# A change to a kernel

A Trainium2 kernel in Tile for eight cores. Each change is traced through the code before it is run; then its result is given, and at the end why.

## The inputs

From the reference program:

~~~python
kernel_name = 'mk_adaln_d1_jaxref_r4_ea2fef'
~~~

The reference program's inputs, by name, type and shape, before any split over the cores:

~~~text
L0_attn_x: bfloat16 [8, 512, 256]
L0_attn_ln_gamma: bfloat16 [256]
L0_attn_ln_beta: bfloat16 [256]
L0_attn_W_in: bfloat16 [1024, 256]
L0_attn_conv_w: bfloat16 [512, 1, 4]
L0_attn_conv_b: bfloat16 [512]
L0_attn_W_out: bfloat16 [256, 512]
L0_attn_A: bfloat16 [16, 16]
L0_attn_Bm: bfloat16 [16, 512]
L0_attn_Cm: bfloat16 [16, 512]
L0_ffn_w1: bfloat16 [8, 256, 1024]
L0_ffn_b1: bfloat16 [8, 1024]
L0_ffn_w2: bfloat16 [8, 1024, 256]
L0_ffn_b2: bfloat16 [8, 256]
L0_ffn_wr: bfloat16 [256, 8]
L0_ffn_br: bfloat16 [8]
L0_c: bfloat16 [8, 256]
L0_wmod: bfloat16 [256, 1536]
~~~

## The kernel

This version passes the check below.

~~~python
import concourse.bass as bass
import concourse.tile as tile
from concourse import mybir
from concourse.libnrt import PhysicalAddress, get_dma_mask_from_physical, logical_to_physical_core_id
from concourse.kernels.custom_comms.operand import DstId, remote_transfer
BF = mybir.dt.bfloat16
FH = mybir.dt.float16
F32 = mybir.dt.float32
I32 = mybir.dt.int32
U32 = mybir.dt.uint32
ET = mybir.EngineType
OP = mybir.AluOpType
AF = mybir.ActivationFunctionType
AX = mybir.AxisListType
EPS = 1e-5
KEEP = set("""slr b1T x2 xh fin ident identh onesH iota_h pcol gsb mT c1T gT gb2 vals slot P gate pcol_i vec ot_0 ot_1""".split()) | {
    f"w{m}_{e}" for m in (1, 2) for e in range(8)}
CORES = ("core_a", "core_b", "hbm")
def input_shard_spec():
    return {
        "L0_attn_x": (CORES, None, None),
        "L0_c": (CORES, None),
    }
def kernel(tc, ins, outs):
    nc = tc.nc
    x_d, c_d, wmod_d = ins["L0_attn_x"], ins["L0_c"], ins["L0_wmod"]
    win_d, wout_d = ins["L0_attn_W_in"], ins["L0_attn_W_out"]
    w1_d, w2_d = ins["L0_ffn_w1"], ins["L0_ffn_w2"]
    from contextlib import ExitStack
    with ExitStack() as ctx:
        cp = ctx.enter_context(tc.tile_pool(name="cp", bufs=1))
        every = cp.tile([128, 4, 8, 256], BF, name="every")
        actx = ExitStack()
        cur = {"p": cp}
        def T(name, shape, dt=F32):
            return (cp if name in KEEP else cur["p"]).tile(shape, dt, name=name)
        cur["p"] = actx.enter_context(tc.tile_pool(name="ap", bufs=1))
        wp = actx.enter_context(tc.tile_pool(name="wp", bufs=2))
        c_row = T("c_row", [1, 256], BF)
        nc.sync.dma_start(out=c_row[:], in_=c_d[:, :])
        x = T("x", [128, 4, 256], BF)
        x_v = x_d[0, :, :].rearrange("(j p) d -> p j d", p=128)
        for j in (0, 2):
            nc.sync.dma_start(out=x[:, j:j + 2, :], in_=x_v[:, j:j + 2, :])
        wmod = T("wmod", [128, 2, 1536], BF)
        wmod_v = wmod_d[:, :].rearrange("(k p) n -> p k n", p=128)
        nc.sync.dma_start(out=wmod[:, :, 0:512], in_=wmod_v[:, :, 0:512])
        win = T("win", [128, 8, 256], BF)
        win_v = win_d[:, :].rearrange("(h p q) d -> p h q d", h=2, p=128)
        nc.sync.dma_start(out=win[:, 0:4, :], in_=win_v[:, 0])
        nc.sync.dma_start(out=win[:, 4:8, :], in_=win_v[:, 1])
        bm = T("bm", [16, 512], BF)
        nc.sync.dma_start(out=bm[:], in_=ins["L0_attn_Bm"][:, :])
        nc.sync.dma_start(out=wmod[:, :, 512:1536], in_=wmod_v[:, :, 512:1536])
        wout = T("wout", [128, 2, 512], BF)
        nc.sync.dma_start(out=wout[:], in_=wout_d[:, :].rearrange("(k p) i -> p k i", p=128))
        a_nat = T("a_nat", [16, 16], BF)
        convw = T("convw", [128, 4, 4], BF)
        vrow = T("vrow", [20, 128], BF)
        nc.sync.dma_start(out=vrow[16:18, :], in_=ins["L0_attn_ln_gamma"][:].rearrange("(k d) -> k d", k=2))
        nc.sync.dma_start(out=vrow[18:20, :], in_=ins["L0_attn_ln_beta"][:].rearrange("(k d) -> k d", k=2))
        nc.sync.dma_start(out=vrow[0:16, :], in_=ins["L0_ffn_b2"][:, :].rearrange("e (k d) -> (e k) d", k=2))
        wr = T("wr", [128, 2, 8], BF)
        nc.sync.dma_start(out=wr[:], in_=ins["L0_ffn_wr"][:, :].rearrange("(k p) e -> p k e", p=128))
        cm = T("cm", [128, 512], BF)
        convb_h = T("convb_h", [128, 4], BF)
        nc.sync.dma_start(out=convb_h[:], in_=ins["L0_attn_conv_b"][:].rearrange("(p q) -> p q", p=128))
        b1h = T("b1h", [8, 1024], BF)
        nc.sync.dma_start(out=b1h[:], in_=ins["L0_ffn_b1"][:, :])
        br = T("br", [1, 8], BF)
        nc.sync.dma_start(out=br[:], in_=ins["L0_ffn_br"][:].rearrange("(o e) -> o e", o=1))
        W1 = [T(f"w1_{e}", [128, 2, 1024], BF) for e in range(8)]
        W2 = [T(f"w2_{e}", [128, 8, 256], BF) for e in range(8)]
        for e in range(8):
            nc.sync.dma_start(out=W1[e][:], in_=w1_d[e, :, :].rearrange("(k p) i -> p k i", p=128))
            nc.sync.dma_start(out=W2[e][:], in_=w2_d[e, :, :].rearrange("(i p) d -> p i d", p=128))
        man = ctx.enter_context(tc.manual_schedule(engines={ET.PE, ET.DVE, ET.Activation, ET.Pool}))
        onesb = T("onesb", [128, 128], BF)
        nc.vector.memset(onesb[:], 1.0)
        onesf = T("onesf", [128, 128])
        nc.vector.memset(onesf[:], 1.0)
        o128 = T("o128", [128, 128], BF)
        nc.vector.memset(o128[:], 1.0 / 128.0)
        warm = T("warm", [1, 8])
        nc.scalar.activation(warm[:], onesf[0:1, 0:8], AF.Silu)
        ident = T("ident", [128, 128], BF)
        nc.gpsimd.affine_select(out=ident[:], in_=onesb[:], pattern=[[-1, 128]], compare_op=OP.is_equal,
                                fill=0.0, base=0, channel_multiplier=1)
        nc.gpsimd.dma_start(out=a_nat[:], in_=ins["L0_attn_A"][:, :])
        nc.gpsimd.dma_start(out=convw[:], in_=ins["L0_attn_conv_w"][:, :, :].rearrange("(p q) o k -> p q (o k)", p=128))
        sel = T("sel", [128, 128])
        nc.gpsimd.affine_select(out=sel[:], in_=onesf[:], pattern=[[1, 128]], compare_op=OP.is_equal,
                                fill=0.0, base=-112, channel_multiplier=-1)
        pw_all = T("pw", [128, 9, 32])
        pw = [pw_all[:, k, :] for k in range(9)]
        mrow, m8row, m64row = T("mrow", [128, 144]), T("m8row", [128, 128]), T("m64row", [128, 112])
        btl = T("btl", [128, 256])
        xp = T("xp", [128, 4, 516], BF)
        c3 = T("c3", [128, 8], BF)
        zbt = T("zbt", [128, 2, 240], BF)
        z2 = T("z2", [128, 240], BF)
        hcar = T("hcar", [128, 8, 8], BF)
        state = T("state", [128, 64, 8], BF)
        mrow_b, m8row_b = T("mrow_b", [128, 144], BF), T("m8row_b", [128, 128], BF)
        for t_ in (pw_all[:], cm[:], mrow[:], m8row[:], m64row[:]):
            nc.vector.memset(t_, 0.0)
        for r_ in (mrow, m8row, m64row):
            nc.vector.tensor_copy(r_[0:16, 0:16], ident[0:16, 0:16])
        nc.gpsimd.dma_start(out=cm[0:16, :], in_=ins["L0_attn_Cm"][:, :])
        for t_ in (btl[:], state[:], hcar[:], mrow_b[:], m8row_b[:], xp[:, :, 0:3], c3[:], zbt[:, :, 0:112], z2[:, 0:112]):
            nc.vector.memset(t_, 0.0)
        xnT = T("xnT", [128, 2, 512], BF)
        yT = T("yT", [128, 4, 512], BF)
        x2 = T("x2", [128, 4, 256])
        xh = T("xh", [128, 4, 256], BF)
        modbc = T("modbc", [128, 3, 256])
        fin = T("fin", [128, 4, 256], BF)
        vec = T("vec", [128, 20])
        gam, bet = vec[:, 16:18], vec[:, 18:20]
        def rstd_of(var, name, between=()):
            between = list(between)
            def gap():
                if between:
                    between.pop(0)()
            n = var.shape[-1]
            ve, yi, t, r = T(name + "v", [128, n]), T(name + "i", [128, n], I32), T(name + "t", [128, n]), T(name, [128, n])
            nc.vector.tensor_scalar_add(ve[:], var, EPS)
            gap()
            nc.vector.tensor_scalar(out=yi[:], in0=ve[:].bitcast(I32), scalar1=-0.5, scalar2=1597463007.0, op0=OP.mult, op1=OP.add)
            y = yi[:].bitcast(F32)
            gap()
            nc.vector.tensor_mul(t[:], y, y)
            gap()
            nc.vector.scalar_tensor_tensor(out=t[:], in0=t[:], scalar=0.6122585141758884, in1=ve[:], op0=OP.mult, op1=OP.mult)
            gap()
            nc.vector.scalar_tensor_tensor(out=t[:], in0=t[:], scalar=-2.0429872213244833, in1=t[:], op0=OP.add, op1=OP.mult)
            gap()
            nc.vector.scalar_tensor_tensor(out=r[:], in0=t[:], scalar=1.8759771596373278, in1=y, op0=OP.add, op1=OP.mult)
            while between:
                gap()
            return r
        def stats(dst, src):
            st = wp.tile([128, 6], F32, name="bnst", bufs=4)
            nc.vector.bn_stats(out=st[:], in_=src)
            return lambda: nc.vector.bn_aggr(out=dst, in_=st[:])
        def gatefix(out, g, name):
            sg, ab = T(name + "s", list(g.shape)), T(name + "a", list(g.shape))
            nc.vector.tensor_scalar(out=sg[:], in0=g, scalar1=0.0, scalar2=2.0, op0=OP.is_ge, op1=OP.mult)
            nc.vector.scalar_tensor_tensor(out=ab[:], in0=g, scalar=-1.0, in1=g, op0=OP.mult, op1=OP.max)
            nc.vector.tensor_scalar_max(ab[:], ab[:], 0.25)
            nc.vector.scalar_tensor_tensor(out=out, in0=sg[:], scalar=-1.0, in1=ab[:], op0=OP.add, op1=OP.mult)
        with tc.tile_pool(name="pa", bufs=1, space=bass.MemoryType.PSUM) as pa:
            def MM():
                return pa.tile([128, 512], F32, name="mm", bufs=8)
            def TR():
                return MM()[:].bitcast(BF)[:, 0:512]
            def SM():
                return MM()[:, 0:128]
            wps = MM()
            def spin(n, after=None):
                if after is not None:
                    nc.tensor.matmul(wps[0:4, 0:4], after, after, start=True, stop=True)
                for _ in range(n):
                    nc.tensor.matmul(wps[:], ident[:], ident[:].unsqueeze(1).broadcast_to([128, 4, 128]), start=True, stop=True)
            S = T("S", [128, 2, 128], BF)
            Sf = T("Sf", [128, 2])
            Sc = T("Sc", [128, 2, 2], BF)
            def power(k):
                ps = SM()
                nc.tensor.matmul(ps[0:16, 0:16], pw[k - 1][:, 16:32], pw[k - 1][:, 0:16], start=True, stop=True)
                nc.tensor.matmul(ps[0:16, 16:32], pw[k - 1][:, 0:16], pw[k - 1][:, 16:32], start=True, stop=True)
                nc.scalar.copy(pw[k][0:16, :], ps[0:16, 0:32])
            def modmm(o, c0, w, start=True):
                for k in range(2):
                    nc.tensor.matmul(o, S[:, k, :], wmod[:, k, c0:c0 + w], start=(start and k == 0), stop=(k == 1))
            def row(r, k, have, take):
                ps = SM()
                nc.tensor.matmul(ps[0:16, 0:take * 16], pw[k][:, 0:16], r[:, 0:take * 16], start=True, stop=True)
                return lambda: nc.scalar.copy(r[0:16, have * 16:(have + take) * 16], ps[0:16, 0:take * 16])
            winT = T("winT", [128, 2, 8, 128], BF)
            def wint(hh, k):
                ps = TR()
                for q in range(4):
                    nc.tensor.transpose(ps[:, q * 128:(q + 1) * 128], win[:, hh * 4 + q, k * 128:(k + 1) * 128], ident[:])
                return lambda: nc.scalar.copy(winT[:, k, hh * 4:hh * 4 + 4, :].rearrange("p q n -> p (q n)"), ps[:])
            xT = T("xT", [128, 2, 512], BF)
            def xtr(k):
                ps = TR()
                for j in range(4):
                    nc.tensor.transpose(ps[:, j * 128:(j + 1) * 128], x[:, j, k * 128:(k + 1) * 128], ident[:])
                return lambda: nc.scalar.copy(xT[:, k, :], ps[:])
            mv1, mv2, mv3 = T("mv1", [128, 4, 2]), T("mv2", [128, 4, 2]), T("mv3", [128, 4, 2])
            sa, ca1, ga = modbc[:, 0, :], modbc[:, 1, :], modbc[:, 2, :]
            diag = T("diag", [128, 16, 128], BF)
            convwf = T("convwf", [128, 16])
            def mkdiag(lo, hi):
                for i in range(lo, hi):
                    nc.gpsimd.tensor_scalar(out=diag[:, i, :], in0=ident[:], scalar1=convwf[:, i:i + 1], scalar2=None, op0=OP.mult)
            spin(3)
            psca, pssa = MM(), MM()
            psc_ = MM()
            for k in range(2):
                nc.tensor.matmul(psc_[:, k * 128:(k + 1) * 128], c_row[0:1, k * 128:(k + 1) * 128], onesb[0:1, 0:128],
                                 start=True, stop=True)
            psA = TR()
            nc.tensor.transpose(psA[0:16, 0:16], a_nat[:], ident[0:16, 0:16])
            nc.tensor.matmul(psca[:, 0:256], o128[:], onesb[:].unsqueeze(1).broadcast_to([128, 2, 128]), start=True, stop=False)
            nc.scalar.activation(S[:], psc_[:, 0:256].rearrange("p (k n) -> p k n", k=2), AF.Silu)
            nc.scalar.copy(pw[0][0:16, 0:16], a_nat[:])
            nc.scalar.copy(pw[0][0:16, 16:32], psA[0:16, 0:16])
            nc.scalar.activation(Sf[:], psc_[:, 0:256:128], AF.Silu)
            nc.gpsimd.tensor_copy(Sc[:, :, 0], Sf[:])
            nc.gpsimd.tensor_sub(Sc[:, :, 1], Sf[:], Sc[:, :, 0])
            nc.gpsimd.tensor_copy(convwf[:], convw[:].rearrange("p q k -> p (q k)"))
            mkdiag(0, 4)
            spin(1)
            modmm(psca[:, 0:256], 256, 256, start=False)
            power(1)
            nc.scalar.copy(ca1, psca[:, 0:256])
            nc.scalar.copy(mrow[0:16, 16:32], pw[0][0:16, 16:32])
            modmm(pssa[:, 0:256], 0, 256)
            power(2)
            nc.scalar.copy(sa, pssa[:, 0:256])
            xt0 = xtr(0)
            ag = [stats(mv1[:, j, :], x[:, j, :]) for j in range(4)]
            for f in ag:
                f()
            v = T("v", [128, 4, 256])
            h = T("h", [128, 4, 256], BF)
            nb1 = T("nb1", [128, 4])
            def vmul(j):
                nc.vector.scalar_tensor_tensor(out=v[:, j, :], in0=x[:, j, :], scalar=mv1[:, j, 0:1], in1=ca1,
                                               op0=OP.subtract, op1=OP.mult)
            def hadd(j):
                nc.vector.scalar_tensor_tensor(out=h[:, j, :], in0=v[:, j, :], scalar=rs1[:, j:j + 1], in1=sa,
                                               op0=OP.mult, op1=OP.add)
            idle = lambda: None
            rs1 = rstd_of(mv1[:, :, 1], "rs1", [idle, idle, lambda: vmul(0), idle, lambda: vmul(1)])
            nc.vector.scalar_tensor_tensor(out=nb1[:], in0=mv1[:, :, 0], scalar=-1.0, in1=rs1[:], op0=OP.mult, op1=OP.mult)
            power(3)
            r1 = row(mrow, 1, 2, 2)
            r1()
            xt1 = xtr(1)
            xt0()
            nc.scalar.copy(m8row[0:16, 16:32], pw[3][0:16, 16:32])
            nc.scalar.activation(v[:, 3, :], x[:, 3, :], AF.Identity, bias=nb1[:, 3:4], scale=rs1[:, 3:4])
            power(4)
            r2 = row(mrow, 2, 4, 4)
            r2()
            xt1()
            nc.gpsimd.tensor_mul(v[:, 3, :], v[:, 3, :], ca1)
            nc.gpsimd.tensor_add(h[:, 3, :], v[:, 3, :], sa)
            mkdiag(4, 8)
            w00 = wint(0, 0)
            spin(1)
            power(5)
            r3 = row(mrow, 3, 8, 1)
            r8a = row(m8row, 4, 2, 2)
            r3()
            r8a()
            w00()
            hadd(0)
            vmul(2)
            hadd(1)
            ag0 = stats(mv2[:, 0, :], h[:, 0, :])
            hadd(2)
            ag1 = stats(mv2[:, 1, :], h[:, 1, :])
            ag2 = stats(mv2[:, 2, :], h[:, 2, :])
            ag0()
            ag1()
            ag3 = stats(mv2[:, 3, :], h[:, 3, :])
            ag2()
            ag3()
            rs2 = rstd_of(mv2[:, :, 1], "rs2")
            nb2 = T("nb2", [128, 4])
            nc.vector.scalar_tensor_tensor(out=nb2[:, 3:4], in0=mv2[:, 3, 0:1], scalar=-1.0, in1=rs2[:, 3:4], op0=OP.mult, op1=OP.mult)
            hn = T("hn", [128, 4, 256], BF)
            for j in range(3):
                nc.vector.tensor_scalar(out=hn[:, j, :], in0=h[:, j, :], scalar1=mv2[:, j, 0:1], scalar2=rs2[:, j:j + 1],
                                        op0=OP.subtract, op1=OP.mult)
            w01 = wint(0, 1)
            spin(1)
            power(6)
            r8b = row(m8row, 5, 4, 4)
            nc.scalar.copy(m64row[0:16, 16:32], pw[6][0:16, 16:32])
            r8b()
            w01()
            w10 = wint(1, 0)
            spin(1)
            power(7)
            w10()
            w11 = wint(1, 1)
            psv = TR()
            nc.tensor.transpose(psv[:, 0:20], vrow[0:20, :], ident[0:20, 0:20])
            bmT = T("bmT", [128, 4, 16], BF)
            psb = TR()
            for q in range(4):
                nc.tensor.transpose(psb[:, q * 16:(q + 1) * 16], bm[:, q:512:4], ident[0:16, 0:16])
            power(8)
            nc.scalar.copy(vec[:], psv[:, 0:20])
            nc.scalar.copy(bmT[:].rearrange("p q s -> p (q s)"), psb[:, 0:64])
            psg = MM()
            modmm(psg[:, 0:256], 512, 256)
            nc.scalar.activation(hn[:, 3, :], h[:, 3, :], AF.Identity, bias=nb2[:, 3:4], scale=rs2[:, 3:4])
            psb2 = MM()
            for q in range(4):
                nc.tensor.matmul(psb2[0:16, 0:256], bmT[:, q, :], win[:, q, :], start=(q == 0), stop=(q == 3))
            nc.scalar.copy(btl[0:16, :], psb2[0:16, 0:256])
            ra = row(m64row, 7, 2, 2)
            nc.scalar.copy(ga, psg[:, 0:256])
            psx = [TR(), TR()]
            for k in range(2):
                for j in range(4):
                    nc.tensor.transpose(psx[k][:, j * 128:(j + 1) * 128], hn[:, j, k * 128:(k + 1) * 128], ident[:])
            gaf = T("gaf", [128, 256])
            gw = T("gw", [128, 256])
            nc.vector.tensor_scalar(out=xnT[:, 0, :], in0=psx[0][:], scalar1=gam[:, 0:1], scalar2=bet[:, 0:1], op0=OP.mult, op1=OP.add)
            nc.scalar.activation(xnT[:, 1, :], psx[1][:], AF.Identity, bias=bet[:, 1:2], scale=gam[:, 1:2])
            zc = []
            for k in range(2):
                ps = SM()
                nc.tensor.matmul(ps[:, 0:128], btl[:, k * 128:(k + 1) * 128], mrow[:, 0:128], start=True, stop=True)
                zc.append(ps)
            ra()
            for k in range(2):
                nc.scalar.copy(zbt[:, k, 112:240], zc[k][:, 0:128])
            gatefix(gaf[:], ga, "gfr")
            def xproj(q):
                ps = MM()
                for k in range(2):
                    nc.tensor.matmul(ps[:], winT[:, k, q, :], xnT[:, k, :], start=(k == 0), stop=(k == 1))
                if q == 1:
                    nc.vector.tensor_copy(xp[:, q, 3:515], ps[:])
                else:
                    nc.scalar.copy(xp[:, q, 3:515], ps[:])
            tz = T("tz", [128, 4, 512], BF)
            xc = T("xc", [128, 4, 512], BF)
            convb = T("convb", [128, 4])
            def zproj(q):
                psz = MM()
                for k in range(2):
                    nc.tensor.matmul(psz[:], winT[:, k, 4 + q, :], xnT[:, k, :], start=(k == 0), stop=(k == 1))
                nc.scalar.activation(tz[:, q, :], psz[:], AF.Tanh, scale=0.5)
            def conv(q):
                psc = MM()
                for tap in range(4):
                    nc.tensor.matmul(psc[:], diag[:, q * 4 + tap, :], xp[:, q, tap:tap + 512], start=(tap == 0), stop=(tap == 3))
                nc.scalar.activation(xc[:, q, :], psc[:], AF.Silu, bias=convb[:, q:q + 1])
            def dconv(q):
                tp = [wp.tile([128, 512], BF, name=f"tp{i}", bufs=2) for i in range(4)]
                def taps():
                    for tap in range(4):
                        nc.vector.tensor_scalar(out=tp[tap][:], in0=xp[:, q, tap:tap + 512],
                                                scalar1=convwf[:, q * 4 + tap:q * 4 + tap + 1], scalar2=None, op0=OP.mult)
                def sums():
                    nc.vector.tensor_add(tp[0][:], tp[0][:], tp[1][:])
                    nc.vector.tensor_add(tp[2][:], tp[2][:], tp[3][:])
                    nc.vector.tensor_add(tp[0][:], tp[0][:], tp[2][:])
                return taps, sums, lambda: nc.scalar.activation(xc[:, q, :], tp[0][:], AF.Silu, bias=convb[:, q:q + 1])
            xproj(0)
            xproj(1)
            rb = row(m64row, 8, 4, 3)
            rb()
            psT = SM()
            for c in range(12):
                for k in range(2):
                    nc.tensor.matmul(psT[:, c * 2:c * 2 + 2], wmod[:, k, c * 128:(c + 1) * 128], Sc[:, k, :], start=(k == 0), stop=(k == 1))
            s1 = T("s1", [128, 64], BF)
            ps = SM()
            n = 0
            for i in range(8):
                for k in range(2):
                    nc.tensor.matmul(ps[:, 0:64], zbt[:, k, (7 - i) * 16:(7 - i) * 16 + 128], xnT[:, k, i:512:8],
                                     start=(n == 0), stop=(n == 15))
                    n += 1
            nc.vector.tensor_copy(s1[:], ps[:, 0:64])
            nc.gpsimd.tensor_copy(mrow_b[0:16, :], mrow[0:16, :])
            nc.gpsimd.tensor_copy(m8row_b[0:16, :], m8row[0:16, :])
            xga_f = T("xga_f", [128, 4, 256])
            xga = T("xga", [128, 4, 256], BF)
            for j in range(4):
                nc.gpsimd.tensor_mul(xga_f[:, j, :], h[:, j, :], gaf[:])
                nc.gpsimd.tensor_add(xga[:, j, :], xga_f[:, j, :], x[:, j, :])
            nc.vector.tensor_copy(convb[:], convb_h[:])
            ps2 = SM()
            nc.tensor.matmul(ps2[:, 0:128], sel[:], m8row[:], start=True, stop=True)
            nc.scalar.copy(z2[:, 112:240], ps2[:, 0:128])
            w11()
            xproj(3)
            xproj(2)
            mT = T("mT", [128, 12])
            nc.vector.reduce_sum(mT[:], psT[:, 0:24].rearrange("p (c v) -> p c v", v=2), axis=AX.X)
            saT, sbT = mT[:, 0:2], mT[:, 6:8]
            c1T = T("c1T", [128, 2, 2])
            nc.vector.tensor_scalar_add(c1T[:], mT[:].rearrange("p (a b k) -> p a b k", a=2, b=3)[:, :, 1, :], 1.0)
            ca1T, cb1T = c1T[:, 0, :], c1T[:, 1, :]
            s2 = T("s2", [128, 8], BF)
            ps = SM()
            for i in range(8):
                nc.tensor.matmul(ps[:, 0:8], z2[:, (7 - i) * 16:(7 - i) * 16 + 128], s1[:, i:64:8], start=(i == 0), stop=(i == 7))
            nc.vector.tensor_copy(s2[:], ps[:, 0:8])
            t3, a3, c3_ = dconv(3)
            t2, a2, c2_ = dconv(2)
            t3()
            z3 = T("z3", [128, 112], BF)
            ps3 = SM()
            nc.tensor.matmul(ps3[:, 0:112], sel[:], m64row[:], start=True, stop=True)
            nc.scalar.copy(z3[:], ps3[:, 0:112])
            zproj(0)
            ps = SM()
            for k in range(7):
                nc.tensor.matmul(ps[0:16, k + 1:8], z3[:, k * 16:(k + 1) * 16], s2[:, 0:7 - k], start=(k == 0), stop=(k == 6),
                                 skip_group_check=True)
            nc.vector.tensor_copy(c3[0:16, 1:8], ps[0:16, 1:8])
            gT = T("gT", [128, 2, 2])
            gatefix(gT[:], mT[:].rearrange("p (a b k) -> p a b k", a=2, b=3)[:, :, 2, :], "gfc")
            gaT, gbT = gT[:, 0, :], gT[:, 1, :]
            a3()
            conv(0)
            c3_()
            ps = SM()
            for jc in range(1, 8):
                nc.tensor.matmul(ps[0:16, jc * 8:(jc + 1) * 8], ident[:, (jc - 1) * 16:jc * 16], s2[:], start=(jc == 1), stop=False,
                                 skip_group_check=True)
            for jc in range(8):
                nc.tensor.matmul(ps[0:16, jc * 8:(jc + 1) * 8], m8row_b[:, jc * 16:(jc + 1) * 16], c3[:], start=False, stop=True,
                                 skip_group_check=True)
            nc.vector.tensor_copy(hcar[0:16].rearrange("p c j -> p j c"), ps[0:16, 0:64].rearrange("p (j c) -> p j c", j=8))
            def bc8(v):
                return v.unsqueeze(2).broadcast_to([128, 2, 8])
            C = T("C", [128, 2, 32])
            wg, wg2 = T("wg", [128, 2, 8]), T("wg2", [128, 2, 8])
            rA, rG = T("rA", [128, 2, 2, 16], BF), T("rG", [128, 2, 2, 8], BF)
            brf = T("brf", [1, 8])
            kc = T("kc", [128, 4, 8])
            nc.vector.tensor_tensor(out=C[:, :, 0:8], in0=wr[:], in1=bc8(cb1T), op=OP.mult)
            nc.vector.tensor_tensor(out=C[:, :, 24:32], in0=wr[:], in1=bc8(sbT), op=OP.mult)
            nc.vector.tensor_tensor(out=wg[:], in0=C[:, :, 0:8], in1=bc8(gaT), op=OP.mult)
            nc.vector.tensor_copy(brf[:], br[:])
            nc.vector.tensor_tensor(out=C[:, :, 8:16], in0=wg[:], in1=bc8(ca1T), op=OP.mult)
            nc.vector.tensor_tensor(out=C[:, :, 16:24], in0=wg[:], in1=bc8(saT), op=OP.mult)
            nc.vector.tensor_scalar_mul(wg2[:], wg[:], 0.5)
            nc.vector.tensor_copy(rA[:, :, 0, :], C[:, :, 0:16])
            nc.vector.tensor_copy(rG[:, :, 0, :], wg2[:])
            nc.vector.tensor_sub(rA[:, :, 1, :], C[:, :, 0:16], rA[:, :, 0, :])
            nc.vector.tensor_sub(rG[:, :, 1, :], wg2[:], rG[:, :, 0, :])
            nc.vector.tensor_scalar_mul(gw[:], gaf[:], 0.5)
            t2()
            conv(1)
            zproj(1)
            ps = MM()
            for j in range(8):
                nc.tensor.matmul(ps[0:16, j * 64:(j + 1) * 64], ident[:, j * 16:(j + 1) * 16], s1[:], start=(j == 0), stop=False,
                                 skip_group_check=True)
            for j in range(8):
                nc.tensor.matmul(ps[0:16, j * 64:(j + 1) * 64], mrow_b[:, (j + 1) * 16:(j + 2) * 16],
                                 hcar[:].rearrange("p c j -> p (c j)"), start=False, stop=True, skip_group_check=True)
            nc.vector.tensor_copy(state[0:16].rearrange("p n j -> p j n"), ps[0:16, :].rearrange("p (j n) -> p j n", j=8))
            state_f = state[:].rearrange("p n j -> p (n j)")
            a2()
            c2_()
            def gate(q):
                psy = MM()
                nc.tensor.matmul(psy[:], ident[:], xc[:, q, :], start=True, stop=False)
                nc.tensor.matmul(psy[:], cm[:, q:512:4], state_f, start=False, stop=True)
                nc.vector.scalar_tensor_tensor(out=yT[:, q, :], in0=tz[:, q, :], scalar=1.0, in1=psy[:], op0=OP.add, op1=OP.mult)
            woutT = T("woutT", [128, 4, 256], BF)
            def woutt(k):
                ps = TR()
                for q in range(4):
                    nc.tensor.transpose(ps[:, q * 128:(q + 1) * 128], wout[:, k, q:512:4], ident[:])
                nc.vector.tensor_tensor(out=woutT[:, :, k * 128:(k + 1) * 128], in0=ps[:].rearrange("p (q n) -> p q n", q=4),
                                        in1=gw[:, k * 128:(k + 1) * 128].unsqueeze(1).broadcast_to([128, 4, 128]), op=OP.mult)
            zproj(3)
            woutt(0)
            zproj(2)
            woutt(1)
            nc.scalar.activation(warm[:], onesf[0:1, 0:8], AF.Gelu)
            psk = SM()
            for k in range(2):
                nc.tensor.matmul(psk[:, 0:32], onesf[:], C[:, k, :], start=(k == 0), stop=False)
            nc.tensor.matmul(psk[:, 24:32], onesf[0:1, :], brf[:], start=False, stop=True)
            nc.scalar.copy(kc[:].rearrange("p a e -> p (a e)"), psk[:, 0:32])
            csum, csp, cst, lb = [kc[:, i, :].unsqueeze(1).broadcast_to([128, 4, 8]) for i in range(4)]
            psw = SM()
            for q in range(4):
                for k in range(2):
                    nc.tensor.matmul(psw[:, q * 16:(q + 1) * 16], wout[:, k, q:512:4], rG[:, k].rearrange("p v e -> p (v e)"),
                                     start=(k == 0), stop=(k == 1))
            psX = SM()
            for j in range(4):
                for k in range(2):
                    nc.tensor.matmul(psX[:, j * 32:(j + 1) * 32], xT[:, k, j * 128:(j + 1) * 128], rA[:, k].rearrange("p v e -> p (v e)"),
                                     start=(k == 0), stop=(k == 1))
            gate(0)
            gate(1)
            ww, wwb = T("ww", [128, 4, 8]), T("wwb", [128, 4, 2, 8], BF)
            XW = T("XW", [128, 4, 16])
            nc.vector.reduce_sum(ww[:], psw[:, 0:64].rearrange("p (q v e) -> p q e v", q=4, v=2), axis=AX.X)
            nc.vector.reduce_sum(XW[:], psX[:].rearrange("p (j v e) -> p j e v", j=4, v=2), axis=AX.X)
            nc.vector.tensor_copy(wwb[:, :, 0, :], ww[:])
            nc.vector.tensor_sub(wwb[:, :, 1, :], ww[:], wwb[:, :, 0, :])
            gate(2)
            iota_h = T("iota_h", [128, 512], FH)
            iota_i = T("iota_i", [128, 512], I32)
            pcol_i = T("pcol_i", [128, 4], I32)
            nc.gpsimd.iota(iota_i[:], pattern=[[1, 512]], base=0, channel_multiplier=0)
            nc.gpsimd.iota(pcol_i[:], pattern=[[128, 4]], base=0, channel_multiplier=1)
            before = T("before", [128, 128], BF)
            nc.gpsimd.affine_select(out=before[:], in_=onesb[:], pattern=[[1, 128]], compare_op=OP.is_gt,
                                    fill=0.0, base=0, channel_multiplier=-1)
            iota8 = T("iota8", [128, 8])
            pcol = T("pcol", [128, 4])
            identh = T("identh", [128, 128], FH)
            onesH = T("onesH", [128, 128], FH)
            nc.gpsimd.tensor_copy(iota8[:], iota_i[:, 0:8])
            nc.gpsimd.tensor_copy(iota_h[:], iota_i[:])
            nc.gpsimd.tensor_copy(pcol[:], pcol_i[:])
            nc.gpsimd.tensor_copy(onesH[:], onesb[:])
            nc.gpsimd.tensor_copy(identh[:], ident[:])
            gb2 = T("gb2", [128, 8, 2])
            for dt_ in range(2):
                nc.gpsimd.tensor_scalar(out=gb2[:, :, dt_], in0=vec[:, dt_:16:2], scalar1=gbT[:, dt_:dt_ + 1], scalar2=None, op0=OP.mult)
            gsb = T("gsb", [128, 2, 1024], BF)
            nc.gpsimd.memset(gsb[:, :, 512:1024], 0.0)
            ots = [T(f"ot_{i}", [128, 2, 512], BF) for i in range(2)]
            for o in ots:
                nc.gpsimd.memset(o[:], 0.0)
            b1T = T("b1T", [128, 8, 8])
            psb1 = TR()
            for i in range(8):
                nc.tensor.transpose(psb1[:, i * 8:(i + 1) * 8], b1h[0:8, i * 128:(i + 1) * 128], ident[0:8, 0:8])
            nc.scalar.copy(b1T[:].rearrange("p i e -> p (i e)"), psb1[:, 0:64])
            def tok(v):
                return v.unsqueeze(2).broadcast_to([128, 4, 8])
            px = [MM(), MM()]
            psl = SM()
            pxj = [px[j // 2][:, (j % 2) * 256:(j % 2) * 256 + 256] for j in range(4)]
            def outp(j, q):
                nc.tensor.matmul(pxj[j], yT[:, q, j * 128:(j + 1) * 128], woutT[:, q, :], start=(q == 0 and j % 2 == 0), stop=False,
                                 skip_group_check=True)
                nc.tensor.matmul(psl[:, j * 16:(j + 1) * 16], yT[:, q, j * 128:(j + 1) * 128],
                                 wwb[:, q].rearrange("p v e -> p (v e)"), start=(q == 0 and j == 0), stop=(q == 3),
                                 skip_group_check=True)
            for q in range(2):
                for j in range(4):
                    outp(j, q)
            for j in range(4):
                nc.tensor.matmul(pxj[j], ident[:], xga[:, j, :], start=False, stop=False, skip_group_check=True)
            LA, Lt = T("LA", [128, 4, 8]), T("Lt", [128, 4, 8])
            nc.vector.tensor_tensor(out=LA[:], in0=csp, in1=tok(mv1[:, :, 0]), op=OP.mult)
            nc.vector.tensor_tensor(out=Lt[:], in0=XW[:, :, 0:8], in1=cst, op=OP.add)
            nc.vector.tensor_sub(LA[:], XW[:, :, 8:16], LA[:])
            nc.vector.tensor_tensor(out=LA[:], in0=LA[:], in1=tok(rs1[:]), op=OP.mult)
            nc.vector.tensor_add(LA[:], LA[:], Lt[:])
            gate(3)
            for j in range(4):
                outp(j, 2)
            for j in range(4):
                outp(j, 3)
            spin(2)
            ag = [stats(mv3[:, j, :], pxj[j]) for j in range(2)]
            nc.vector.reduce_sum(Lt[:], psl[:, 0:64].rearrange("p (j v e) -> p j e v", j=4, v=2), axis=AX.X)
            spin(2, Lt[:, 0, 0:4])
            ag += [stats(mv3[:, j, :], pxj[j]) for j in range(2, 4)]
            for f in ag:
                f()
            lg = T("lg", [128, 4, 8])
            Lm = T("Lm", [128, 4, 8])
            spin(3, mv3[:].rearrange("p j v -> p (j v)")[:, 0:4])
            rs3 = rstd_of(mv3[:, :, 1], "rs3", [
                lambda: nc.vector.tensor_add(LA[:], LA[:], Lt[:]),
                lambda: nc.vector.tensor_tensor(out=Lm[:], in0=csum, in1=tok(mv3[:, :, 0]), op=OP.mult),
                lambda: None,
                lambda: nc.vector.tensor_sub(LA[:], LA[:], Lm[:]),
            ])
            spin(1, rs3[:])
            nb3 = T("nb3", [128, 4])
            nc.vector.tensor_tensor(out=LA[:], in0=LA[:], in1=tok(rs3[:]), op=OP.mult)
            nc.vector.scalar_tensor_tensor(out=nb3[:], in0=mv3[:, :, 0], scalar=-1.0, in1=rs3[:], op0=OP.mult, op1=OP.mult)
            nc.vector.tensor_tensor(out=lg[:], in0=LA[:], in1=lb, op=OP.add)
            spin(2, lg[:, 0, 0:4])
            for j in range(4):
                nc.scalar.activation(xh[:, j, :], pxj[j], AF.Identity, bias=nb3[:, j:j + 1], scale=rs3[:, j:j + 1])
            for j in range(2):
                nc.scalar.copy(x2[:, 2 * j:2 * j + 2, :].rearrange("p a d -> p (a d)"), px[j][:])
            mx, ix = T("mx", [128, 4, 8]), T("ix", [128, 4, 8], U32)
            for j in range(4):
                nc.vector.max(mx[:, j, :], lg[:, j, :])
            for j in range(4):
                nc.vector.max_index(ix[:, j, :], mx[:, j, :], lg[:, j, :])
            gate_ = T("gate", [128, 4])
            nc.gpsimd.tensor_sub(gate_[:], mx[:, :, 0], mx[:, :, 1])
            nc.scalar.activation(gate_[:], gate_[:], AF.Tanh, scale=0.5)
            nc.gpsimd.tensor_scalar(out=gate_[:], in0=gate_[:], scalar1=0.5, scalar2=0.5, op0=OP.mult, op1=OP.add)
            oc = T("oc", [128, 4, 16], BF)
            i8b = iota8[:].unsqueeze(1).broadcast_to([128, 4, 8])
            ixb = ix[:, :, 0].unsqueeze(2).broadcast_to([128, 4, 8])
            nc.vector.tensor_tensor(out=oc[:, :, 0:8], in0=i8b, in1=ixb, op=OP.is_equal)
            nc.vector.tensor_tensor(out=oc[:, :, 8:16], in0=i8b, in1=ixb, op=OP.is_gt)
            psr, pst = SM(), SM()
            for i in range(4):
                nc.tensor.matmul(psr[:, 0:32], onesb[:], oc[:, i, 8:16].unsqueeze(1).broadcast_to([128, 4, 8]), start=(i == 0), stop=False,
                                 skip_group_check=True)
            for i in range(3):
                nc.tensor.matmul(psr[:, (i + 1) * 8:32], onesb[:], oc[:, i, 0:8].unsqueeze(1).broadcast_to([128, 3 - i, 8]),
                                 start=False, stop=False, skip_group_check=True)
            nc.tensor.matmul(psr[:, 0:32].rearrange("p (j e) -> p j e", j=4), before[:], oc[:, :, 0:8], start=False, stop=True,
                             skip_group_check=True)
            for j in range(4):
                nc.tensor.matmul(pst[:, 0:16], onesb[:], oc[:, j, :], start=(j == 0), stop=(j == 3))
            spin(2)
            sl3 = T("sl3", [128, 4, 8])
            nc.vector.tensor_mul(sl3[:], oc[:, :, 0:8], psr[:, 0:32].rearrange("p (j e) -> p j e", j=4))
            slot = T("slot", [128, 4])
            vals = T("vals", [1, 16], I32)
            slr = T("slr", [128, 512], FH)
            nc.vector.reduce_sum(slot[:], sl3[:], axis=AX.X)
            nc.vector.tensor_scalar_max(vals[:, 0:8], pst[0:1, 0:8], 1.0)
            nc.vector.tensor_copy(vals[:, 8:16], pst[0:1, 8:16])
            P = T("P", [128, 4, 512], BF)
            for j in range(4):
                nc.vector.tensor_scalar(out=P[:, j, :], in0=iota_h[:], scalar1=slot[:, j:j + 1], scalar2=None, op0=OP.is_equal)
            ds4 = T("ds4", [128, 4, 128], FH)
            for j in range(4):
                nc.vector.tensor_scalar(out=ds4[:, j, :], in0=identh[:], scalar1=slot[:, j:j + 1], scalar2=None, op0=OP.mult)
            why = "counts of 512 tokens computed on this core"
            def counts(eng, *shape):
                _, v = nc.values_load_multi_w_load_instructions(vals[0:1, 0:8], engines=[eng.engine], min_val=1, max_val=512,
                                                                skip_runtime_bounds_check_because=why)
                for e in range(8):
                    eng.move_shape([eng.shape_register(e)], [[(1, v[e]), *shape]])
            _, vb = nc.values_load_multi_w_load_instructions(vals[0:1, 8:16], engines=[ET.DVE], min_val=0, max_val=512,
                                                             skip_runtime_bounds_check_because=why)
            counts(nc.vector, (1, 1), (1, 1), (1, 1))
            counts(nc.scalar, (1, 1), (1, 1), (1, 1))
            pg = [MM(), MM()]
            for k in range(2):
                for j in range(4):
                    nc.tensor.matmul(pg[k][:], xh[:, j, k * 128:(k + 1) * 128], P[:, j, :], start=(j == 0), stop=(j == 3))
                if k == 0:
                    nc.vector.tensor_scalar(out=gsb[:, 0, 0:512], in0=pg[0][:], scalar1=cb1T[:, 0:1], scalar2=sbT[:, 0:1],
                                            op0=OP.mult, op1=OP.add)
                    pq = MM()
                    nc.tensor.matmul(pq[:], onesH[:], ds4[:].rearrange("p j n -> p (j n)"), start=True, stop=True)
                    nc.scalar.copy(slr[:], pq[:])
            counts(nc.tensor, (1, 1), (1, 1), (1, 1))
            nc.scalar.activation(gsb[:, 1, 0:256], pg[1][:, 0:256], AF.Identity, bias=sbT[:, 1:2], scale=cb1T[:, 1:2])
            nc.vector.tensor_scalar(out=gsb[:, 1, 256:512], in0=pg[1][:, 256:512], scalar1=cb1T[:, 1:2], scalar2=sbT[:, 1:2],
                                    op0=OP.mult, op1=OP.add)
        actx.close()
        cur["p"] = ctx.enter_context(tc.tile_pool(name="mp", bufs=1, reuse_waits="tile"))
        wp = ctx.enter_context(tc.tile_pool(name="wm", bufs=2, reuse_waits="tile"))
        OT = T("OT", [128, 2, 1024], BF)
        PT = T("PT", [128, 4, 512], BF)
        with tc.tile_pool(name="pm", bufs=1, space=bass.MemoryType.PSUM) as pm:
            def W(dt=F32):
                return pm.tile([128, 2, 512], F32, name="w", bufs=3)
            def Q():
                return pm.tile([128, 512], F32, name="q", bufs=2)
            hms, ges = {}, {}
            def window(e):
                ges[e] = wp.tile([128, 2, 512], BF, name="ge", bufs=3)
                nc.vector.tensor_copy(ges[e][:], gsb[:, :, bass.ds(vb[e], 512)])
            def up(e):
                g = ges.pop(e)
                r = nc.tensor.shape_register(e)
                ra = nc.scalar.shape_register(e)
                hm = wp.tile([128, 8, 512], BF, name="hm", bufs=2)
                hms[e] = hm
                for i2 in range(4):
                    ph = W()
                    for u_ in range(2):
                        i = i2 * 2 + u_
                        for k in range(2):
                            nc.tensor.matmul(ph[:, u_, :].shape_from_register(r), W1[e][:, k, i * 128:(i + 1) * 128],
                                             g[:, k, :].shape_from_register(r), start=(k == 0), stop=(k == 1))
                    for u_ in range(2):
                        i = i2 * 2 + u_
                        nc.scalar.activation(hm[:, i, :].shape_from_register(ra), ph[:, u_, :].shape_from_register(ra), AF.Gelu,
                                             bias=b1T[:, i, e:e + 1])
            def down(e):
                r = nc.tensor.shape_register(e)
                rv = nc.vector.shape_register(e)
                hm = hms.pop(e)
                po = [Q(), Q()]
                ot = ots[e % 2]
                for dt_ in range(2):
                    for i in range(8):
                        nc.tensor.matmul(po[dt_][:].shape_from_register(r), W2[e][:, i, dt_ * 128:(dt_ + 1) * 128],
                                         hm[:, i, :].shape_from_register(r), start=(i == 0), stop=(i == 7))
                for dt_ in range(2):
                    nc.vector.tensor_scalar(out=ot[:, dt_, :].shape_from_register(rv), in0=po[dt_][:].shape_from_register(rv),
                                            scalar1=gbT[:, dt_:dt_ + 1], scalar2=gb2[:, e, dt_:dt_ + 1], op0=OP.mult, op1=OP.add)
                nc.vector.tensor_copy(OT[:, :, bass.ds(vb[e], 512)], ot[:])
            ges[0] = gsb[:, :, 0:512]
            window(1)
            up(0)
            window(2)
            for e in range(1, 8):
                up(e)
                down(e - 1)
                if e + 2 < 8:
                    window(e + 2)
                if e in (1, 2, 3, 4):
                    s_ = e - 1
                    nc.vector.tensor_scalar(out=PT[:, s_, :], in0=slr[:], scalar1=pcol[:, s_:s_ + 1], scalar2=None, op0=OP.is_equal)
            down(7)
            O = T("O", [128, 4, 256], BF)
            for s_ in range(4):
                ps = W()[:, 0, :].bitcast(BF)
                for dt_ in range(2):
                    nc.tensor.transpose(ps[:, dt_ * 128:(dt_ + 1) * 128], OT[:, dt_, s_ * 128:(s_ + 1) * 128], ident[:])
                if s_ % 2:
                    nc.vector.tensor_copy(O[:, s_, :], ps[:, 0:256])
                else:
                    nc.scalar.copy(O[:, s_, :], ps[:, 0:256])
            for j in range(4):
                ps = W()[:, 0, :]
                for s_ in range(4):
                    nc.tensor.matmul(ps[:, 0:256], PT[:, s_, j * 128:(j + 1) * 128], O[:, s_, :], start=(s_ == 0), stop=(s_ == 3))
                nc.vector.scalar_tensor_tensor(out=fin[:, j, :], in0=ps[:, 0:256], scalar=gate_[:, j:j + 1], in1=x2[:, j, :],
                                               op0=OP.mult, op1=OP.add)
        o_v = outs[0][:, :, :].rearrange("b (j p) d -> p j b d", p=128)
        with tc.collective(replica_groups=[list(range(8))], shared_outs=[every[:]], sems=4) as cc:
            for arm in tc.SwitchCoreId([ET.Pool, ET.SP, ET.Activation], n=512):
                r = arm.logical % 8
                def route(src_logical, dst_logical):
                    node = arm.node_id_4 & 1
                    a = logical_to_physical_core_id(src_logical % 128, node, trn_type="TRN2")
                    b = logical_to_physical_core_id(dst_logical % 128, node, trn_type="TRN2")
                    return PhysicalAddress.from_phys(b), get_dma_mask_from_physical(a, b)
                if r != 0:
                    dst, mask = route(arm.logical, arm.logical - r)
                    for j in range(4):
                        cc.remote_dma_fused([remote_transfer(dst_ids=[DstId(rid=dst.rid, pnc=dst.pnc)], dma_engine_mask=mask,
                                                             remote_sem=cc.sems[j].sem, src=fin[:, j, :], dst=every[:, j, r, :])])
                else:
                    total = sum(bin(route(arm.logical + k, arm.logical)[1]).count("1") for k in range(1, 8))
                    cc.wait_entry_barrier(synchronizes=[every[:]])
                    nc.sync.dma_start(out=o_v[:, :, 0, :], in_=fin[:])
                    for j in range(4):
                        cc.wait_inc(cc.sems[j], total, acquire=[every[:, j]])
                        eng = nc.sync if j % 2 == 0 else nc.scalar
                        eng.dma_start(out=o_v[:, j, 1:8, :], in_=every[:, j, 1:8, :])
~~~

## The check

Each version is built for the chip and then run in the instruction-level simulator with its race detector on. The run must end, and the outputs must be finite and agree with the reference within bounds. A version can fail by a data race, a semaphore race, a deadlock, NaN or inf, wrong values, a read of memory that it has not written, or a refusal by the build. The simulator fills memory that was never written with NaN and refuses most reads of bytes that still belong to an earlier tile. Tile gives a tile its slot at its first write; tiles of one tag take their slots in the order in which the code first writes them, while other ready work may be reordered; a deadlock over slots is found when the kernel is built.

## Change 1, to the kernel above

~~~diff
--- before.py
+++ after.py
@@ -13,7 +13,7 @@
 AF = mybir.ActivationFunctionType
 AX = mybir.AxisListType
 EPS = 1e-5
-KEEP = set("""slr b1T x2 xh fin ident identh onesH iota_h pcol gsb mT c1T gT gb2 vals slot P gate pcol_i vec ot_0 ot_1""".split()) | {
+KEEP = set("""b1 erow slr x2 xh fin ident identh onesH iota_h pcol gsb mT c1T gT gb2 vals slot P gate pcol_i vec ot_0 ot_1""".split()) | {
     f"w{m}_{e}" for m in (1, 2) for e in range(8)}
 CORES = ("core_a", "core_b", "hbm")
 def input_shard_spec():
@@ -65,8 +65,6 @@
         cm = T("cm", [128, 512], BF)
         convb_h = T("convb_h", [128, 4], BF)
         nc.sync.dma_start(out=convb_h[:], in_=ins["L0_attn_conv_b"][:].rearrange("(p q) -> p q", p=128))
-        b1h = T("b1h", [8, 1024], BF)
-        nc.sync.dma_start(out=b1h[:], in_=ins["L0_ffn_b1"][:, :])
         br = T("br", [1, 8], BF)
         nc.sync.dma_start(out=br[:], in_=ins["L0_ffn_br"][:].rearrange("(o e) -> o e", o=1))
         W1 = [T(f"w1_{e}", [128, 2, 1024], BF) for e in range(8)]
@@ -97,6 +95,7 @@
         btl = T("btl", [128, 256])
         xp = T("xp", [128, 4, 516], BF)
         c3 = T("c3", [128, 8], BF)
+        b1 = T("b1", [128, 1024], BF)
         zbt = T("zbt", [128, 2, 240], BF)
         z2 = T("z2", [128, 240], BF)
         hcar = T("hcar", [128, 8, 8], BF)
@@ -521,16 +520,15 @@
             gb2 = T("gb2", [128, 8, 2])
             for dt_ in range(2):
                 nc.gpsimd.tensor_scalar(out=gb2[:, :, dt_], in0=vec[:, dt_:16:2], scalar1=gbT[:, dt_:dt_ + 1], scalar2=None, op0=OP.mult)
+            nc.gpsimd.memset(b1[:], 0.0)
+            nc.gpsimd.dma_start(out=b1[0:8, :], in_=ins["L0_ffn_b1"][:, :])
             gsb = T("gsb", [128, 2, 1024], BF)
             nc.gpsimd.memset(gsb[:, :, 512:1024], 0.0)
             ots = [T(f"ot_{i}", [128, 2, 512], BF) for i in range(2)]
             for o in ots:
                 nc.gpsimd.memset(o[:], 0.0)
-            b1T = T("b1T", [128, 8, 8])
-            psb1 = TR()
-            for i in range(8):
-                nc.tensor.transpose(psb1[:, i * 8:(i + 1) * 8], b1h[0:8, i * 128:(i + 1) * 128], ident[0:8, 0:8])
-            nc.scalar.copy(b1T[:].rearrange("p i e -> p (i e)"), psb1[:, 0:64])
+            erow = T("erow", [128, 8, 512], BF)
+            nc.gpsimd.tensor_copy(erow[:], ident[:, 0:8].unsqueeze(2).broadcast_to([128, 8, 512]))
             def tok(v):
                 return v.unsqueeze(2).broadcast_to([128, 4, 8])
             px = [MM(), MM()]
@@ -633,7 +631,7 @@
             _, vb = nc.values_load_multi_w_load_instructions(vals[0:1, 8:16], engines=[ET.DVE], min_val=0, max_val=512,
                                                              skip_runtime_bounds_check_because=why)
             counts(nc.vector, (1, 1), (1, 1), (1, 1))
-            counts(nc.scalar, (1, 1), (1, 1), (1, 1))
+            counts(nc.scalar, (512, 2), (1, 1), (1, 1))
             pg = [MM(), MM()]
             for k in range(2):
                 for j in range(4):
@@ -672,13 +670,12 @@
                     ph = W()
                     for u_ in range(2):
                         i = i2 * 2 + u_
+                        nc.tensor.matmul(ph[:, u_, :].shape_from_register(r), b1[:, i * 128:(i + 1) * 128],
+                                         erow[:, e, :].shape_from_register(r), start=True, stop=False)
                         for k in range(2):
                             nc.tensor.matmul(ph[:, u_, :].shape_from_register(r), W1[e][:, k, i * 128:(i + 1) * 128],
-                                             g[:, k, :].shape_from_register(r), start=(k == 0), stop=(k == 1))
-                    for u_ in range(2):
-                        i = i2 * 2 + u_
-                        nc.scalar.activation(hm[:, i, :].shape_from_register(ra), ph[:, u_, :].shape_from_register(ra), AF.Gelu,
-                                             bias=b1T[:, i, e:e + 1])
+                                             g[:, k, :].shape_from_register(r), start=False, stop=(k == 1))
+                    nc.scalar.activation(hm[:, i2 * 2:i2 * 2 + 2, :].shape_from_register(ra), ph[:].shape_from_register(ra), AF.Gelu)
             def down(e):
                 r = nc.tensor.shape_register(e)
                 rv = nc.vector.shape_register(e)
~~~

### Trace

1. The hunks in order.
   - `KEEP` gains `b1` and `erow` and loses `b1T`, so both new tiles live in `cp`.
   - `b1h` [8,1024] and its sync DMA go.
   - `b1` [128,1024] BF is declared.
   - On Pool, `b1` is memset and rows 0:8 are loaded by DMA. `b1T`, its PSUM tile `psb1` (tag `mm`), eight transposes and one ACT copy go.
   - `erow` [128,8,512] BF is written by a Pool copy.
   - ACT's shape registers take `(512, 2)` as their second pair.
   - In `up`, each bank of `ph` (tag `w`) gets a bias matmul first, and two ACTIVATEs with a bias become one over `ph[:]`.

2. Who writes `b1` before the PE reads it? `nc.gpsimd.memset(b1[:], 0.0)` fills all 128 partitions and 1024 columns. Then `nc.gpsimd.dma_start(out=b1[0:8, :], ...)` overwrites rows 0 to 7. The two overlap, so Tile records a write-after-write edge on the tile and puts a semaphore wait between them; the PE read then depends on both. Source and destination are both [8,1024], with the dtype the old sync DMA moved without a cast. Rows 8 to 127 hold zero, not NaN, so a K=128 contraction is finite. Nothing rebinds the Python name `b1` before `up` uses it.

3. What does `erow` hold? `ident[:, 0:8].unsqueeze(2).broadcast_to([128, 8, 512])` gives erow[p,e,n] = 1 when p equals e. The Pool copy reads and writes SBUF only, partition for partition. Each Q7 core therefore reads the 16 partitions of `ident` that it wrote itself, so the Trainium skill's GPSIMD warning about partitions of another core does not apply. Bias product: out[m,n] = sum over p of b1[p, i·128+m]·erow[p,e,n] = b1[e, i·128+m]. At e=0,i=0 this is columns 0:128 of row 0; at e=3,i=4, columns 512:640 of row 3; at e=7,i=7, columns 896:1024 of row 7. The old `b1T[:, i, e]` came from the same cells. A bf16 value times 1 plus exact zeros, added in fp32, is the same bias.

4. Do the accumulation flags hold? In bank u_ of `ph` the order is bias matmul with start=True, then k=0 and k=1 with start=False, the last with stop=True. All three use the PE register `r` with count v[e], so the same columns are set and then added to. The next start=True, for u_=1, goes to another 2 KiB bank because `ph` is [128,2,512] F32. The Trainium skill's PSUM page says a first matmul clears bits only in its own bank, so bank 0's sum is untouched. The group is sound, for v=1 as for v=512.

5. Is the ACT shape right? The register now holds `[(1, v[e]), (512, 2), (1,1), (1,1)]`. For `ph[:]`, a step of 512 fp32 elements is 2048 bytes, the start of the second bank. For `hm[:, i2 * 2:i2 * 2 + 2, :]` a step of 512 bf16 elements is 1024 bytes, the next i. With i2=0 elements 0..v-1 and 512..512+v-1 are covered; with i2=3 the start is 3072 and the second run begins at 3584, ending by 4095, inside the tile. If the pairs were taken in the other nesting order, input and output would be walked alike, and an elementwise function gives the same bytes. The later dimension is a step along the partition, which is what the SBUF page requires.

6. Does another reader of ACT's registers get the wrong shape? `nc.scalar.shape_register(e)` occurs only in `up`. PE keeps `counts(nc.tensor, (1, 1), ...)` and DVE its own call, so the 2-D form reaches no other instruction. One ACTIVATE reading two banks is legal: the Trainium skill's advanced-details page allows several PSUM banks in one instruction. At most 1024 elements per partition are read.

7. PE against ACT on `ph`: could a matmul write a bank while ACT reads it? The ACTIVATE now depends on the matmuls of both banks and the release of `ph` on that one reader. The next `W()` takes one of three slots, 6 banks, beside two `q` banks, 8 in all. With i2=3 of one expert and i2=0 of the next the reuse wait is on the ACTIVATE three tiles earlier, which depends on nothing later. No cycle forms.

8. Removing `psb1` takes one tile out of the `mm` sequence. After `psX` and the gates, live tiles are `wps`, `px` twice, `psl` and gate(3)'s `psy`: 5 of 8. ACT loses the wait on the transposes; nobody else used it, since `b1T` has no remaining reader. `b1h` has none either.

9. Space: growth is 8192 for `erow`, with `b1` replacing `b1h` at 2048 and `b1T` freeing 256. `cp` in bytes: every 16384, weights 65536, slr 1024, x2 4096, xh and fin 4096, three identity/ones tiles 768, iota_h 1024, gsb 4096, P 4096, ots 4096, small ones padded about 480, b1 2048, erow 8192: 115936. `ap` adds up, in running totals: inputs through br 17312; through the zeroed rows and xp 26720; through modbc 39104; through convwf 52576; through bmT 60960; through s1 71360; through z3 77760; through woutT 80544; through iota8 83392; through ds4 85472. `wp` has 8 `tp` buffers of 1024 and 4 padded `bnst`: 8320. Total 115936 + 85472 + 8320 = 209728. The limit is about 208 KiB (224 KiB less 16 KiB), so about 3,100 bytes remain. Tight, but it fits.

10. After `actx.close()` phase two needs OT 4096, PT 4096, O 2048, ge 6144, hm 16384: 32768 in all, over the 93792 released. `erow` and `b1` sit in `cp`, so they are not overwritten by those tiles, which is what their entries in `KEEP` secure.

11. Does the Pool queue stall later work? The `erow` copy of 4096 elements runs ahead of `nc.gpsimd.tensor_sub(gate_[:], ...)`, delaying it only. Its input `ident` is long finished and it waits on no later instruction.

12. Weighing: every suspicion closes on values, order and banks. The remaining risk is the thin SBUF margin, and after it the builder's acceptance of a 2-D shape register. The riskiest new access is the two-bank ACT read through `(512, 2)`; the [128,2,512] shape of `ph` and the 512-element row of `hm` make its steps exact. The forecast is a pass.

Verdict before the run: it passes the check (chance of passing: 82 in 100).

### Result

The version passed the check.

## Why change 1 passed

A near version deadlocked:

~~~text
concourse.bass_interp.DeadlockException: Deadlock detected!
Tile w_1158 (needed by I-1159, InstMatmult from kernel.py::673) is waiting for a slot of tag 'w' (without tag= or offset=, a tile's tag is its name) of pool 'pm' (bufs=3); all of that tag's slots are held by w_1134, w_1142, w_1150.
If the tiles on a line above must be live at the same time, raise bufs= for their tag or give some of them another tag.
Core 0, ins I-1119, BassTilePoolBoundary (release boundary of pool ap) from kernel.py::649 deadlocked waiting for instruction I-1300, InstMatmult from kernel.py::673 to complete in instruction I-1119
[cut]
~~~

From that version to this one:

~~~diff
--- before.py
+++ after.py
@@ -14,5 +14,5 @@
 AX = mybir.AxisListType
 EPS = 1e-5
-KEEP = set("""slr b1T x2 xh fin ident identh onesH iota_h pcol gsb mT c1T gT gb2 vals slot P gate pcol_i vec ot_0 ot_1""".split()) | {
+KEEP = set("""b1 erow slr x2 xh fin ident identh onesH iota_h pcol gsb mT c1T gT gb2 vals slot P gate pcol_i vec ot_0 ot_1""".split()) | {
     f"w{m}_{e}" for m in (1, 2) for e in range(8)}
 CORES = ("core_a", "core_b", "hbm")
~~~

The easiest place to break was where `b1` and `erow` live. The bias matmul in `up` reads both after `actx.close()`, and `T` puts a name in `cp` only if `KEEP` lists it; otherwise a tile made before the close, as these two are, goes to pool `ap`. The line that holds is `KEEP = set("""b1 erow slr x2 ...""")`.

The near version differs only in that line. There both tiles belonged to `ap`, so the boundary I-1119 had to wait for their later readers; the message names I-1300, an `InstMatmult` from the same line as I-1159. I-1159 lacks a `w` slot because w_1134, w_1142 and w_1150 hold all three. Those are likely the first three `ph` of `up(0)`. Each is freed after its ACTIVATE into `hm`. `hm` comes from pool `wm`, opened after the close with `reuse_waits="tile"`, so it likely sits in space that `ap` must first release. Boundary, matmul, slot, ACTIVATE, boundary: a cycle, which the message confirms in part and the code completes.

The rule comes from the code and the message: a tile read after its pool closes holds up the release. In `cp`, `b1` and `erow` add no such reader. The bias sum, the `(512, 2)` shape and the bank flags also hold.

On a chip. No chip run of this version is shown, and a pass in the simulator leaves that open.

The trace in hindsight. The forecast was right, but step 10 held the decisive line and gave it the wrong effect: "not overwritten by those tiles, which is what their entries in KEEP secure". Without them the build deadlocks at the release boundary; nothing is overwritten.

Step 9: six running totals are false. "through convwf 52576" is 50080, "bmT 60960" is 58720, "s1 71360" is 71168, "z3 77760" is 77568, "woutT 80544" is 80416 and "iota8 83392" is 83264. The end, 85472, and the total 209728 recount correctly.

Step 11 says that the `erow` copy delays `nc.gpsimd.tensor_sub(gate_[:], ...)` only; the ACT Tanh and the Pool `tensor_scalar` on `gate_` depend on it and are delayed too, which costs time and not correctness.

Step 12 names the thin SBUF margin as the remaining risk and the two-bank ACT read as the riskiest new access; the run settles that it and the space are accepted by the checker.

To carry over. When a change makes code after a pool's close read a new tile, check that the tile's name is placed in a pool that outlives the close; otherwise the closing pool's release can wait on readers that themselves need its space.
